# A change to a kernel

A Trainium2 kernel in raw Bass. Each change is traced through the code before it is run; then its result is given, and at the end why.

## The inputs

The reference program's inputs, by name, type and shape:

~~~text
x: float32 [16, 256, 256]
ctx_1024: float32 [16, 256, 256]
L0_xattn_igate_kernel: float32 [768, 4]
L0_xattn_igate_bias: float32 [4]
L0_xattn_fgate_kernel: float32 [768, 4]
L0_xattn_fgate_bias: float32 [4]
L0_xattn_outnorm_scale: float32 [256]
L0_ffn_w_gate: float32 [768, 256]
L0_ffn_w_up: float32 [768, 256]
L0_ffn_w_down: float32 [256, 768]
~~~

## The kernel

This version passes the check below. Parts that the changes do not touch are left out, as marked.

~~~python
from contextlib import ExitStack
import concourse.bass as bass
from concourse import mybir
F32 = mybir.dt.float32
F16 = mybir.dt.float16
I16 = mybir.dt.int16
I32 = mybir.dt.int32
U32 = mybir.dt.uint32
ALU = mybir.AluOpType
ACT = mybir.ActivationFunctionType
AX = mybir.AxisListType
P = 128
BATCH = 16
SEQ = 256
HID = 256
NH = 4
DH = HID // NH
FF = 768
HALVES = SEQ // P
KT = HID // P
UNROLL = 4
PAIR = 2
PAIRS = BATCH // PAIR
# ... lines 24 to 26 left out
SCORES = NH * (SEQ + P)
CH = 512
CHUNKS = BATCH * SEQ // CH
FT = FF // P
SLOT = FT * CH
PAIRC = 2 * CH
# ... lines 33 to 38 stand in the diff
NORM_EPS = 1e-6
TINY = 1e-12
W_UNIT = 4096.0
Q_UNIT = 256.0
NEVER = 1.0e30
def bass_xattn_ffn(nc, x, ctx_nat, ctx_t, gate_w, gate_b, norm_scale, w_gate, w_up, w_down, out):
    x1_dram = nc.dram_tensor("x1_spill", (PAIRS, P, PAIR * HALVES * HID), F32, kind="Internal").ap()
    max_dram = nc.dram_tensor("running_max", (BATCH * NH, SEQ), F32, kind="Internal").ap()
    up_dram = nc.dram_tensor("up_spill", (4, P, SLOT), F32, kind="Internal").ap()
    es = ExitStack()
    with es:
        def sb(name, shape, dt=F32):
            return es.enter_context(nc.sbuf_tensor(name, shape, dt))
        def sem(name):
            return es.enter_context(nc.semaphore(name))
        A_TMP = 8 * SLOT
        A_X = 12 * SLOT
        arena = sb("arena", [P, A_X + BATCH * HALVES * HID])
        def at(off, n):
            return arena[:, off:off + n]
        def at_dyn(off, n):
            return arena[:, bass.ds(off, n)]
# ... lines 61 to 67 left out
        wg_parts = wg_area[:, 0:2 * KT * FF].rearrange("p (i k f) -> p i k f", i=2, k=KT)
        wu_parts = sb("wu_parts", [P, 2, KT, FF], F16)
        wd_parts = sb("wd_parts", [P, 2, FT, HID], F16)
        gates = sb("gates", [P, HALVES, BATCH, GC])
        scale_row = sb("scale_row", [P, HID])
        ident = sb("ident", [P, P])
        tri = sb("tri", [P, P])
        ones = sb("ones", [P, P])
# ... lines 76 to 79 left out
        a_nat = sb("a_nat", [P, HALVES, BATCH * NH])
        floor_nat = sb("floor_nat", [P, HALVES, BATCH * NH])
        run_max = sb("run_max", [BATCH * NH, SEQ])
# ... lines 83 to 93 left out
        xmax = sb("xmax", [P, BATCH])
        gmax = sb("gmax", [P, CHUNKS * FP])
        umax = sb("umax", [P, CHUNKS * FP])
        gsmax = sb("gsmax", [P, CHUNKS * FP])
        omax = sb("omax", [P, CHUNKS * FP])
        red = sb("red", [P, 8])
        allmax = sb("allmax", [P, 8])
        sc = sb("sc", [P, 32])
        q_nat = [at(A_TMP + i * 512, 512) for i in range(2)]
# ... lines 103 to 112 stand in the diff
            at(A_TMP + i * P, P).rearrange("p (s b h) -> p s b h", s=HALVES, b=BATCH) for i in range(7)]
        a_row = at(A_TMP + 1024, SEQ)[0:BATCH * NH, :]
        max_bc = [at(A_TMP + i * 1024, 1024).rearrange("p (h s) -> p h s", h=NH) for i in range(2)]
        max_hi = [at(A_TMP + 2048 + i * 512, 512).rearrange("p (h s) -> p h s", h=NH) for i in range(2)]
        decay = [at(A_TMP + 3072 + i * SCORES, SCORES) for i in range(2)]
        head = [at(A_TMP + 6144 + i * 512, 512) for i in range(2)]
        square = at(A_TMP + 7168, 512)
        xn = [at(A_TMP + 7680 + i * 512, 512) for i in range(2)]
        v_aug = [at(A_TMP + 8704 + i * PAIR * HALVES * NH * VC, PAIR * HALVES * NH * VC)
                 .rearrange("p (b s h c) -> p b s h c", b=PAIR, s=HALVES, h=NH) for i in range(2)]
        x_int = [at(A_TMP + i * 512, 512).bitcast(I16) for i in range(2)]
# ... lines 124 to 133 left out
        def col(i):
            return sc[:, i:i + 1]
        psum = es.enter_context(nc.psum_tensor("psum", [P, 8, CH], F32))
        bank = [psum[:, i, :] for i in range(8)]
# ... lines 138 to 141 left out
        consts_loaded = sem("consts_loaded")
        w_loaded = sem("w_loaded")
        consts_set = sem("consts_set")
        tri_zero = sem("tri_zero")
        ident_zero = sem("ident_zero")
        w_step = sem("w_step")
# ... lines 148 to 153 stand in the diff
        w_hi = sem("w_hi")
        w_parts = sem("w_parts")
        stats_raw = sem("stats_raw")
        stats_done = sem("stats_done")
        rstd_eps = sem("rstd_eps")
        rstd_ready = sem("rstd_ready")
# ... lines 160 to 164 left out
        scores_ready = sem("scores_ready")
        scores_evac = sem("scores_evac")
# ... lines 167 to 187 left out
        m_cs = sem("m_cs")
        m_csc = sem("m_csc")
        m_a = sem("m_a")
        m_at = sem("m_at")
        m_ac = sem("m_ac")
# ... lines 193 to 195 left out
        m_add = sem("m_add")
# ... lines 197 to 273 left out
        ctx_loaded = [sem(f"ctx_loaded{i}") for i in range(BATCH // UNROLL)]
# ... lines 275 to 280 left out
        def due(count):
            return not isinstance(count, int) or count > 0
        def apart(eng, count):
            if not isinstance(count, int):
                eng.sem_inc(passed, 1)
        def over_batches(eng, steps, tail=0):
            for b in range(UNROLL):
                steps(b, b)
            with eng.Fori(1, BATCH // UNROLL) as it:
                for u in range(UNROLL):
                    steps(it * UNROLL + u, u)
            for b in range(BATCH, BATCH + tail):
                steps(b, b % UNROLL)
        def lagging(part, lag, b, u):
            n = b - lag
            if isinstance(b, int) and not 0 <= n < BATCH:
                return
            part(n, (u - lag) % UNROLL)
# ... lines 299 to 306 left out
        def x_of(n, half):
            off = A_X + n * (HALVES * HID) + half * HID
            return at(off, HID) if isinstance(n, int) else at_dyn(off, HID)
        def x_batch(n):
            off = A_X + n * (HALVES * HID)
            return at(off, HALVES * HID) if isinstance(n, int) else at_dyn(off, HALVES * HID)
        def ctx_of(n):
            off = A_CTX + n * (KT * SEQ)
# ... lines 315 to 318 left out
        def chunk_xq(c, part, k):
            o = c * (4 * CH) + part * (2 * CH) + k * CH
            return xq[:, o:o + CH] if isinstance(c, int) else xq[:, bass.ds(o, CH)]
        block = es.enter_context(nc.Block())
        @block.sync
        def _(sp):
            sp.dma_start(gate_w_raw[:, :, :].rearrange("p k g -> p (k g)"), gate_w).then_inc(consts_loaded, 16)
            sp.dma_start(gate_bias[:, :], gate_b.partition_broadcast(P)).then_inc(consts_loaded, 16)
            sp.dma_start(scale_row[:, :], norm_scale.partition_broadcast(P)).then_inc(consts_loaded, 16)
            def x_pair(b):
                off = A_X + b * (HALVES * HID)
# ... lines 330 to 340 stand in the diff
            def load_x(g):
                for p in range(UNROLL // PAIR):
                    if due(g * 16):
# ... lines 344 to 349 stand in the diff
                for i in range(PAIR):
# ... lines 351 to 359 stand in the diff
            sp.wait_ge(m_floor, 1)
            def load_max(n, u):
                if due((n - 1) * 2):
                    sp.wait_ge(exp_done, (n - 1) * 2)
                rows = max_dram[n * NH:(n + 1) * NH, :] if isinstance(n, int) else max_dram[bass.ds(n * NH, NH), :]
                sp.dma_start(max_bc[u % 2].rearrange("p h s -> p (h s)"),
                             rows.rearrange("h s -> (h s)").partition_broadcast(P)).then_inc(max_loaded[u % 2], 16)
            def loads3(g):
# ... lines 368 to 374 stand in the diff
                        store_x1(g - 1, u)
            def store_x1(g, u):
                if isinstance(g, int) and g < 0:
                    return
# ... lines 379 to 385 stand in the diff
                store_x1(BATCH // UNROLL - 1, u)
            for c in range(4):
                sp.wait_ge(umax_done, (c + 1) * FP)
                sp.dma_start(up_dram[c, :, :], at((c + 8) * SLOT, SLOT)).then_inc(up_spilled[c], 16)
            for c in range(4):
                sp.wait_ge(up_spilled[c], 16)
            sp.wait_ge(u_psum, CHUNKS * FP)
            for c in range(4):
                if c >= 2:
                    sp.wait_ge(o_first, c - 1)
                    sp.wait_ge(o_rest, (FP - 1) * (c - 1))
                sp.dma_start(at(O_SLOTS[c + 4] * SLOT, SLOT), up_dram[c, :, :]).then_inc(up_back[c], 16)
            sp.wait_ge(omax_done, CHUNKS * FP)
            def store_y(k):
                sp.wait_ge(yo_ready, (k + 1) * 4)
                sp.dma_start(out[ORDER[k], :, :], y_out[k % 2]).then_inc(y_stored[k % 2], 16)
            for k in range(CHUNKS):
                if due((k - 1) * 4):
                    sp.wait_ge(yo_ready, (k - 1) * 4)
                sp.dma_start(x1_in[k % 2], x1_dram[ORDER[k], :, :]).then_inc(x1_back[k % 2], 16)
# ... lines 406 to 408 left out
            for i in range(2):
                sp.wait_ge(y_stored[i], 16 * CHUNKS // 2)
        @block.gpsimd
        def _(pool):
            pool.memset(ident[:, :], 0.0).then_inc(ident_zero, 1)
            pool.memset(tri[:, :], 1.0).then_inc(tri_zero, 1)
# ... lines 415 to 417 left out
            pool.affine_select(out=ident[:, :], in_=ident[:, :], compare_op=ALU.not_equal, fill=1.0, base=0,
                               pattern=[[-1, P]], channel_multiplier=1)
            pool.wait_ge(tri_zero, 1)
            pool.affine_select(out=tri[:, :], in_=tri[:, :], compare_op=ALU.is_ge, fill=0.0, base=0,
                               pattern=[[1, P]], channel_multiplier=-1).then_inc(consts_set, 1)
            def rstd1(n, v):
                s = v % 2
                pool.wait_ge(stats_done, n + 1)
                apart(pool, n + 1)
                pool.tensor_scalar(rstd[:, s, :, :], mean_var[:, s, :, 1:2], LN_EPS, None, ALU.add).then_inc(rstd_eps, 1)
# ... lines 428 to 442 stand in the diff
                loads = (n // UNROLL + 1) * 32 if isinstance(n, int) else v_count(v)
                pool.wait_ge(v_loaded[p], loads)
                apart(pool, loads)
                mean = gates[:, :, n, 2 * NH:GC] if isinstance(n, int) else gates[:, :, bass.ds(n, 1), 2 * NH:GC].rearrange("p s b h -> p s (b h)")
                pool.tensor_copy(v_aug[p][:, v % PAIR, :, :, DH + 1], mean).then_inc(v_ready, 1)
            def masks(n, v):
                s = v % 2
                loads = (n // 2 + 1) * 16 if isinstance(n, int) else max_count(v)
                pool.wait_ge(max_loaded[s], loads)
                apart(pool, loads)
                pool.affine_select(out=max_hi[s], in_=max_bc[s][:, :, P:SEQ], compare_op=ALU.is_ge, fill=NEVER, base=0,
# ... lines 454 to 466 left out
            def residual(n, v):
# ... lines 468 to 471 left out
                pool.tensor_tensor(h2, h2, scale_row[:, :].unsqueeze(1).broadcast_to([P, HALVES, HID]), ALU.mult).then_inc(ys_ready, 1)
                pool.wait_ge(ys_ready, n + 1)
                apart(pool, n + 1)
                pool.tensor_tensor(x_batch(n), x_batch(n), head[s], ALU.add).then_inc(x1_ready, 1)
            def rstd2(n, v):
# ... lines 477 to 479 left out
                pool.tensor_scalar(rstd[:, s, :, :], mean_var[:, s, :, 1:2], LN_EPS, None, ALU.add).then_inc(rstd2_eps, 1)
# ... lines 481 to 497 left out
            def over_partitions(i, local, everywhere):
                pool.wait_ge(local, 1)
                pool.partition_all_reduce(allmax[:, i:i + 1], red[:, i:i + 1], P, bass.bass_isa.ReduceOp.max).then_inc(everywhere, 1)
# ... lines 501 to 509 left out
            def combine_rest(k, gate_slot, up_slot):
                for j in range(1, FP):
                    pool.wait_ge(gsq_rest, k * (FP - 1) + j)
                    apart(pool, k * (FP - 1) + j)
                    pool.wait_ge(uq_ready, k * FP + (j + 1))
                    apart(pool, k * FP + (j + 1))
                    pool.tensor_tensor(int_pair(up_slot, j), int_pair(gate_slot, j), int_pair(up_slot, j), ALU.mult).then_inc(o_rest, 1)
            combine_rest(0, 4, O_SLOTS[0])
            with pool.Fori(1, 4) as k:
                combine_rest(k, k + 4, k + 8)
            for k in range(4, CHUNKS):
                combine_rest(k, k - 4, O_SLOTS[k])
# ... lines 522 to 533 stand in the diff
                    apart(act, (n - 1) * 2)
                act.activation(c_parts[v % 2][:, 0:KT * SEQ], ctx_of(n), ACT.Copy, scale=col(MUL_C)).then_inc(c_hi, 1)
            def query_high(n, v):
                act.wait_ge(q_trans, n + 1)
                apart(act, n + 1)
                if due((n - 1) * 2):
                    act.wait_ge(scores_ready, (n - 1) * 2)
                    apart(act, (n - 1) * 2)
                act.activation(q_parts[v % 2][:, 0:KT * SEQ], bank[v % 2][:, :], ACT.Copy, scale=Q_UNIT).then_inc(q_hi, 1)
            def evac_gates(n, v):
# ... lines 544 to 547 left out
                act.activation(dst, bank[2][:, 0:HALVES * 2 * GW].rearrange("p (s g) -> p s g", s=HALVES), ACT.Copy).then_inc(gates_evac, 1)
            def evac_scores(n, v):
                for key_half in range(HALVES):
                    width = 2 * (SEQ - key_half * P)
                    act.wait_ge(scores_ready, n * 2 + (key_half + 1))
                    apart(act, n * 2 + (key_half + 1))
                    act.activation(scores_of(n, key_half * NH * SEQ, 2 * width).rearrange("p (i n) -> p i n", i=2),
                                   psum[:, 3 + 2 * key_half:5 + 2 * key_half, 0:width], ACT.Copy,
                                   scale=col(FAC_S)).then_inc(scores_evac, 1)
            def step1(b, u):
                lagging(context_high, 1, b, u)
                lagging(query_high, 1, b, u)
                lagging(evac_gates, 2, b, u)
# ... lines 561 to 574 stand in the diff
            def decays_low(n, v):
                s = v % 2
                act.wait_ge(masked, n + 1)
                apart(act, n + 1)
                if due(n - 1):
                    act.wait_ge(pv_done, n - 1)
                    apart(act, n - 1)
                for h in range(NH):
                    last = act.activation(decay[s][:, place(h) * SEQ:(place(h) + 1) * SEQ], max_bc[s][:, h, :], ACT.Exp,
                                          bias=a_col(0, n, h), scale=-1.0)
# ... lines 585 to 598 left out
            def evac_xnt(n, v):
                act.wait_ge(xnt_psum, n + 1)
                apart(act, n + 1)
                act.activation(scores_of(n, 0, 512), bank[4 + v % 2][:, :], ACT.Copy).then_inc(xnt_ready, 1)
# ... lines 603 to 608 left out
            def quant_x(c):
# ... lines 610 to 614 left out
                act.activation(x_int[0].rearrange("p (k b t) -> p b k t", k=KT, b=PAIR),
                               v.rearrange("p (b n) -> p b n", b=PAIR)[:, :, 0:512].rearrange("p b (k t) -> p b k t", k=KT),
                               ACT.Copy, scale=col(INV_X)).then_inc(xi_ready, 1)
            def evac_proj(psum_sem, evac_sem, c, slot):
                for j in range(FP):
                    act.wait_ge(psum_sem, c * FP + (j + 1))
                    apart(act, c * FP + (j + 1))
                    act.activation(slot_pair(slot, j), bank_pair[j], ACT.Copy).then_inc(evac_sem, 1)
# ... lines 623 to 628 left out
            def gate_chain(c, up_slot):
                for j in range(FP):
                    act.activation(int_pair(c, j), slot_pair(c, j), ACT.Copy, scale=col(INV_G)).then_inc(gq_ready, 1)
                    act.wait_ge(u_psum, c * FP + (j + 1))
                    apart(act, c * FP + (j + 1))
                    act.activation(slot_pair(up_slot, j), bank_pair[j], ACT.Copy).then_inc(u_evac, 1)
# ... lines 635 to 639 left out
                    act.activation(sig[j], int_pair(c, j), ACT.Sigmoid, scale=col(SG)).then_inc(sig_ready, 1)
# ... lines 641 to 647 left out
            def quant(k, gate_slot, up_slot):
                for j in range(FP):
                    if j > 0:
                        g = int_pair(gate_slot, j)
                        act.activation(g, g, ACT.Copy, scale=col(INV_GS)).then_inc(gsq_rest, 1)
                    act.activation(int_pair(up_slot, j), slot_pair(up_slot, j), ACT.Copy, scale=col(INV_U)).then_inc(uq_ready, 1)
# ... lines 654 to 661 left out
            for k in range(CHUNKS):
                for j in range(2):
                    if due(2 * k + j - 1):
                        act.wait_ge(op_ready, 2 * k + j - 1)
                        apart(act, 2 * k + j - 1)
                    act.activation(o_int[j], at(O_SLOTS[k] * SLOT + j * SLOT // 2, SLOT // 2).bitcast(I32), ACT.Copy,
                                   scale=col(INV_O)).then_inc(oi_ready, 1)
# ... lines 669 to 686 stand in the diff
                for k in range(KT):
                    for half in range(HALVES):
                        last = pe.transpose(bank[s][:, k * SEQ + half * P:k * SEQ + (half + 1) * P],
                                            q_nat[s][:, half * HID + k * P:half * HID + (k + 1) * P], ident[:, :])
                last.then_inc(q_trans, 1)
            def gates_and_scores(n, v):
                s = v % 2
                ct, qt = (t[s].rearrange("p (i k t) -> p i k t", i=2, k=KT) for t in (c_parts, q_parts))
                if due(n):
# ... lines 696 to 708 left out
                for key_half in range(HALVES):
                    if due((n - 1) * 2 + (key_half + 1)):
                        pe.wait_ge(scores_evac, (n - 1) * 2 + (key_half + 1))
                    width = SEQ - key_half * P
                    for hp in range(NH // 2):
                        for i, (cp, qp) in enumerate(((0, 0), (0, 1), (1, 0))):
                            for odd in range(2):
                                r = DH * odd
                                last = pe.matmul(bank[3 + 2 * key_half + odd][:, hp * width:(hp + 1) * width],
                                                 ct[r:r + DH, cp, hp, key_half * P:(key_half + 1) * P],
                                                 qt[r:r + DH, qp, hp, key_half * P:SEQ], start=(i == 0), stop=(i == 2))
                    last.then_inc(scores_ready, 1)
            def step1(b, u):
                lagging(transposes, 1, b, u)
# ... lines 723 to 742 stand in the diff
                    pe.wait_ge(v_ready, n + 1)
                    if due(n - 1):
                        pe.wait_ge(head_ready, n - 1)
                pe.wait_ge(c_ready, 2 * n + (half + 1))
                for h in range(NH):
                    o = bank[2 * s + half][:, h * VC:(h + 1) * VC]
                    last = pe.matmul(o, decay[s][:, place(h) * SEQ + half * P:place(h) * SEQ + (half + 1) * P],
                                     v_aug[v // PAIR][:, v % PAIR, 0, h, :], start=True, stop=(half == 0))
                    if half == 1:
                        last = pe.matmul(o, decay[s][:, NH * SEQ + place(h) * P:NH * SEQ + (place(h) + 1) * P],
                                         v_aug[v // PAIR][:, v % PAIR, 1, h, :], start=False, stop=True)
# ... lines 754 to 785 left out
            pe.wait_ge(w_parts, 9)
            pe.wait_ge(xnt_ready, BATCH)
# ... lines 788 to 814 left out
        def _(dve):
            dve.wait_ge(consts_loaded, 48)
            dve.tensor_reduce(red[:, 6:7], gate_w_raw[:, :, :], AX.XY, ALU.max, apply_absolute_value=True).then_inc(gw_max, 1)
            dve.tensor_copy(gate_w_sum[:, KT:2 * KT, :], gate_w_raw[:, 0:KT, :])
            dve.tensor_tensor(gate_w_sum[:, 0:KT, :], gate_w_raw[:, KT:2 * KT, :], gate_w_raw[:, 2 * KT:3 * KT, :],
                              ALU.add).then_inc(gw_sum, 1)
            dve.memset(gate_w_parts[:, :, :], 0.0).then_inc(gw_zero, 1)
# ... lines 822 to 864 stand in the diff
                dve.tensor_reduce(xmax[:, i:i + 1], at(A_CTX + i * n, n), AX.X, ALU.max, apply_absolute_value=True).then_inc(c_max, 1)
            dve.wait_ge(c_max, BATCH // UNROLL)
            dve.tensor_reduce(red[:, 7:8], xmax[:, 0:BATCH // UNROLL], AX.X, ALU.max).then_inc(gc_rowmax, 1)
            dve.wait_ge(gc_allmax, 1)
            dve.tensor_scalar(sc[:, P2_G:P2_C + 1].bitcast(U32), allmax[:, 6:8].bitcast(U32), 0x7F800000, None,
                              ALU.bitwise_and).then_inc(gate_scale_step, 1)
            dve.wait_ge(gate_scale_step, 1)
            dve.tensor_scalar(sc[:, P2_G:P2_C + 1], sc[:, P2_G:P2_C + 1], 2.0 ** -60, None, ALU.max).then_inc(gate_scale_step, 1)
            dve.wait_ge(gate_scale_step, 2)
            dve.reciprocal(sc[:, MUL_G:MUL_C + 1], sc[:, P2_G:P2_C + 1]).then_inc(gate_scale_step, 1)
            dve.wait_ge(gate_scale_step, 3)
            dve.tensor_scalar(sc[:, MUL_G:MUL_C + 1], sc[:, MUL_G:MUL_C + 1], W_UNIT, None, ALU.mult).then_inc(gate_scale_step, 1)
            dve.tensor_scalar(sc[:, FAC_G:FAC_C + 1], sc[:, P2_G:P2_C + 1], 1.0 / W_UNIT, None, ALU.mult).then_inc(gate_scale_step, 1)
# ... lines 878 to 887 left out
            dve.tensor_tensor(gate_w_parts[:, :, GC:GC + 2 * NH], gate_w_sum[:, :, :], gate_w_parts[:, :, 0:2 * NH],
                              ALU.subtract).then_inc(gw_ready, 1)
            reg = [None]
            def stats(n, v):
                s, p = v % 2, v // PAIR
                dve.wait_ge(x_loaded[p], 16 * (n // UNROLL + 1) if isinstance(n, int) else reg[0] * 16 + 16)
# ... lines 894 to 901 left out
            def norm_q(n, v):
# ... lines 903 to 908 left out
            def query_low(n, v):
                s = v % 2
                dve.wait_ge(q_hi, n + 1)
                dve.scalar_tensor_tensor(q_parts[s][:, KT * SEQ:], bank[s][:, :], Q_UNIT, q_parts[s][:, 0:KT * SEQ],
                                         ALU.mult, ALU.subtract).then_inc(qt_ready, 1)
            def context_low(n, v):
                s = v % 2
                dve.wait_ge(c_hi, n + 1)
                dve.scalar_tensor_tensor(c_parts[s][:, KT * SEQ:], ctx_of(n), col(MUL_C), c_parts[s][:, 0:KT * SEQ],
                                         ALU.mult, ALU.subtract).then_inc(c_lo, 1)
            def step1(b, u):
                lagging(norm_q, 1, b, u)
# ... lines 921 to 933 stand in the diff
            dve.wait_ge(m_gsum, 1)
            gates_flat = gates[:, :, :, :].rearrange("p s b g -> p (s b) g")
            dve.tensor_scalar(gate_sum[:, :, 1, 0:2 * NH], gate_sum[:, :, 1, 0:2 * NH], col(FAC_QG), None, ALU.mult).then_inc(m_gq, 1)
            dve.tensor_scalar(gates_flat[:, :, 2 * NH:GC], gate_sum[:, :, 0, 2 * NH:GC], col(FAC_C), None, ALU.mult)
            dve.wait_ge(m_gq, 1)
            dve.scalar_tensor_tensor(gates_flat[:, :, 0:2 * NH], gate_sum[:, :, 0, 0:2 * NH], col(FAC_CG),
                                     gate_sum[:, :, 1, 0:2 * NH], ALU.mult, ALU.add).then_inc(m_gates, 1)
            dve.wait_ge(m_gates, 1)
            bias_bc = lambda i: gate_bias[:, i * NH:(i + 1) * NH].unsqueeze(1).unsqueeze(1).broadcast_to([P, HALVES, BATCH, NH])
            dve.tensor_tensor(fz, gates[:, :, :, NH:2 * NH], bias_bc(1), ALU.add).then_inc(m_fz, 1)
            dve.wait_ge(m_fz, 1)
            dve.tensor_tensor(csum, gates[:, :, :, 0:NH], bias_bc(0), ALU.add).then_inc(m_ib, 1)
# ... lines 946 to 962 stand in the diff
                for half in range(HALVES):
                    o = bank[2 * s + half][:, 0:NH * VC].rearrange("p (h c) -> p h c", h=NH)
                    last = dve.tensor_copy(o_cols[:, s, half * NH:(half + 1) * NH, :], o[:, :, DH:VC])
                last.then_inc(cols_ready, 1)
                dve.wait_ge(cols_ready, n + 1)
                if due(n - 1):
                    dve.wait_ge(x1_ready, n - 1)
                for half in range(HALVES):
                    o = bank[2 * s + half][:, 0:NH * VC].rearrange("p (h c) -> p h c", h=NH)
                    mean = o_cols[:, s, half * NH:(half + 1) * NH, 1:2].broadcast_to([P, NH, DH])
# ... lines 973 to 982 left out
                dve.tensor_scalar(floor_w[:, s, :], floor_n[:, s, :], NORM_EPS, LN_EPS ** 0.5, ALU.add, ALU.mult).then_inc(w_ready, 1)
            def products(n, v, half):
                off, size = ((0, NH * SEQ), (NH * SEQ, NH * P))[half]
                part = decay[v % 2][:, off:off + size]
                dve.wait_ge(exp_done, 2 * n + (half + 1))
                dve.tensor_tensor(part, part, scores_of(n, off, size), ALU.mult).then_inc(c_ready, 1)
            def head_variance(n, v):
# ... lines 990 to 993 left out
                dve.tensor_reduce(sumsq[:, s, :], square.rearrange("p (g c) -> p g c", c=DH), AX.X, ALU.add).then_inc(ssq_ready, 1)
                dve.wait_ge(ssq_ready, n + 1)
                dve.scalar_tensor_tensor(head_var[:, s, :], sumsq[:, s, :], 1.0 / DH, floor_w2[:, s, :],
                                         ALU.mult, ALU.add).then_inc(var_ready, 1)
# ... lines 998 to 1023 left out
            def max_xn(n, v):
                dve.wait_ge(xnt_ready, n + 1)
                dst = xmax[:, n:n + 1] if isinstance(n, int) else xmax[:, bass.ds(n, 1)]
                dve.tensor_reduce(dst, scores_of(n, 0, 512), AX.X, ALU.max, apply_absolute_value=True).then_inc(xmax_ready, 1)
# ... lines 1028 to 1037 left out
            def partition_max(i, src, name):
                dve.tensor_reduce(red[:, i:i + 1], src, AX.X, ALU.max).then_inc(name, 1)
            dve.wait_ge(xmax_ready, BATCH)
            partition_max(1, xmax[:, :], red_x)
            dve.wait_ge(all_x, 1)
            dve.tensor_scalar(col(SX), allmax[:, 1:2], 1.0 / QMAX16, TINY, ALU.mult, ALU.max).then_inc(sx0, 1)
            dve.wait_ge(sx0, 1)
            dve.reciprocal(col(INV_X), col(SX)).then_inc(inv_x, 1)
            dve.tensor_tensor(col(CG), col(SX), col(WFAC), ALU.mult).then_inc(sx1, 1)
            dve.wait_ge(sx1, 1)
            dve.wait_ge(x1_stored, 16 * PAIRS)
            def split_x(c):
# ... lines 1050 to 1055 left out
                dve.tensor_tensor(view(1), x_int[0], view(0), ALU.subtract).then_inc(xq_ready, 1)
            def max_proj(evac, table, slot_of, done):
                def f(c):
                    for j in range(FP):
# ... lines 1060 to 1062 left out
                        dve.tensor_reduce(dst, slot_pair(slot_of(c), j), AX.X, ALU.max, apply_absolute_value=True).then_inc(done, 1)
# ... lines 1064 to 1073 left out
            dve.tensor_tensor(col(SG), allmax[:, 2:3], col(CG), ALU.mult).then_inc(g_scale_step, 1)
            dve.wait_ge(g_scale_step, 1)
            dve.tensor_scalar(col(SG), col(SG), 1.0 / QMAX16, TINY, ALU.mult, ALU.max).then_inc(g_scale_step, 1)
            dve.wait_ge(g_scale_step, 2)
            dve.reciprocal(col(INV_G), col(SG)).then_inc(g_scale_step, 1)
# ... lines 1079 to 1081 left out
            def max_gs(c, j):
# ... lines 1083 to 1085 left out
                dve.tensor_reduce(dst, int_pair(c, j), AX.X, ALU.max, apply_absolute_value=True).then_inc(gsmax_done, 1)
            def gate_chain(c, up_slot):
                for j in range(FP):
# ... lines 1089 to 1091 left out
                    dve.tensor_reduce(dst, slot_pair(up_slot, j), AX.X, ALU.max, apply_absolute_value=True).then_inc(umax_done, 1)
# ... lines 1093 to 1106 left out
            dve.tensor_reduce(red[:, 3:4], gsmax[:, :], AX.X, ALU.max).then_inc(red_gs, 1)
            dve.tensor_reduce(red[:, 4:5], umax[:, :], AX.X, ALU.max).then_inc(red_u, 1)
            dve.wait_ge(all_gs, 1)
            dve.tensor_tensor(col(SGS), allmax[:, 3:4], col(SGK), ALU.mult).then_inc(gs_scale_step, 1)
            dve.wait_ge(gs_scale_step, 1)
            dve.tensor_scalar(col(SGS), col(SGS), 1.0 / QMAX16, TINY, ALU.mult, ALU.max).then_inc(gs_scale_step, 1)
            dve.wait_ge(gs_scale_step, 2)
            dve.reciprocal(col(INV_GS), col(SGS)).then_inc(gs_scale_step, 1)
# ... lines 1115 to 1118 left out
            dve.tensor_tensor(col(SU), allmax[:, 4:5], col(CG), ALU.mult).then_inc(u_scale_step, 1)
            dve.wait_ge(u_scale_step, 1)
            dve.tensor_scalar(col(SU), col(SU), 1.0 / QMAX16, TINY, ALU.mult, ALU.max).then_inc(u_scale_step, 1)
            dve.wait_ge(u_scale_step, 2)
            dve.reciprocal(col(CU), col(SU)).then_inc(u_scale_step, 1)
# ... lines 1124 to 1127 left out
            def max_o(k, j, slot):
# ... lines 1129 to 1134 left out
                dve.tensor_reduce(dst, int_pair(slot, j), AX.X, ALU.max, apply_absolute_value=True).then_inc(omax_done, 1)
# ... lines 1136 to 1156 left out
            dve.tensor_tensor(col(SO), allmax[:, 5:6], col(SGU), ALU.mult).then_inc(o_scale_step, 1)
            dve.wait_ge(o_scale_step, 1)
            dve.tensor_scalar(col(SO), col(SO), 1.0 / QMAX16, TINY, ALU.mult, ALU.max).then_inc(o_scale_step, 1)
            dve.wait_ge(o_scale_step, 2)
            dve.reciprocal(col(CO), col(SO)).then_inc(o_scale_step, 1)
            dve.wait_ge(o_scale_step, 3)
            dve.tensor_tensor(col(INV_O), col(CO), col(SGU), ALU.mult).then_inc(inv_o, 1)
            dve.tensor_tensor(col(SO_), col(SO), col(WFAC), ALU.mult).then_inc(co_ready, 1)
            dve.wait_ge(co_ready, 1)
            def split_o(n, v):
                for j in range(2):
# ... lines 1168 to 1170 left out
                    hi, lo = (o_parts[v][:, (i * FT + 3 * j) * CH:(i * FT + 3 * j + 3) * CH] for i in range(2))
                    dve.tensor_copy(hi, o_int[j]).then_inc(o_hi, 1)
                    dve.wait_ge(o_hi, 2 * n + (j + 1))
                    dve.tensor_tensor(lo, o_int[j], hi, ALU.subtract).then_inc(op_ready, 1)
            def finish(n, v, count):
# ... lines 1176 to 1178 left out
                for t in range(4):
                    dve.wait_ge(y_psum, 4 * n + (t + 1))
                    sl = slice(t * HID, (t + 1) * HID)
                    dve.scalar_tensor_tensor(y_out[v][:, sl], bank[t][:, 0:HID], col(SO_), x1_in[v][:, sl],
                                             ALU.mult, ALU.add).then_inc(yo_ready, 1)
# ... lines 1184 to 1221 left out
~~~

## The check

Each version is built for the chip and then run in the instruction-level simulator with its race detector on. The run must end, and the outputs must be finite and agree with the reference within bounds. A version can fail by a data race, a semaphore race, a deadlock, NaN or inf, wrong values, a read of memory that it has not written, or a refusal by the build. The simulator fills memory that was never written with NaN and refuses most reads of bytes that still belong to an earlier tile.

## Change 1, to the kernel above

~~~diff
--- before.py
+++ after.py
@@ -33,6 +33,8 @@
 FP = FT // 2
 BLOCK = 32
 STRIPS = 3 * FF * HID // (P * HID)
+W_PARTS = BATCH - UNROLL
+W_PART = STRIPS * HID // W_PARTS
 QMAX16 = 2.0 ** 15 - 1.0
 QMAX4 = 7.0
 LN_EPS = 1e-5
@@ -103,10 +105,12 @@
         q_parts = [at(A_TMP + 1024 + i * 512, 512).bitcast(F16) for i in range(2)]
         c_parts = [at(A_TMP + 2048 + i * 512, 512).bitcast(F16) for i in range(2)]
         gates_raw = at(A_TMP + 3072, HALVES * BATCH * 2 * GW).rearrange("p (s b g) -> p s b g", s=HALVES, b=BATCH)
-        w_nat = at(A_TMP, STRIPS * HID)
-        w_int = at(A_TMP + STRIPS * HID, STRIPS * HID // 2).bitcast(I16)
-        w_tmp = [at(A_TMP + STRIPS * HID * 3 // 2 + i * 512, 512) for i in range(2)]
-        block_max, block_s, block_inv = [at(A_TMP + 8192 + i * STRIPS * 8, STRIPS * 8) for i in range(3)]
+        w_int = at(A_TMP + 5376, W_PART // 2).bitcast(I16)
+        block_max = at(A_TMP + 5568, STRIPS * HID // BLOCK)
+        block_s, block_inv = [at(A_TMP + 5712 + i * W_PART // BLOCK, W_PART // BLOCK) for i in range(2)]
+        w_tmp = [at(A_TMP + 6144 + i * 512, 512) for i in range(2)]
+        A_W = A_TMP + 7680
+        w_nat = at(A_W, STRIPS * HID)
         gate_sum = at(A_TMP + 4608, HALVES * BATCH * 2 * GC).rearrange("p (b i g) -> p b i g", i=2, g=GC)
         A_CTX = BATCH * (SCORES - KT * SEQ)
         fz, fabs, fexp, fln, lf, csum, eneg = [
@@ -148,6 +152,8 @@
         w_rowmax = sem("w_rowmax")
         w_allmax = sem("w_allmax")
         w_dq = sem("w_dq")
+        w_scale_step = sem("w_scale_step")
+        w_rounded = sem("w_rounded")
         w_fac = sem("w_fac")
         w_tr = sem("w_tr")
         w_sc = sem("w_sc")
@@ -330,11 +336,6 @@
                 return at(off, PAIR * HALVES * HID) if isinstance(b, int) else at_dyn(off, PAIR * HALVES * HID)
             def dram_pair(t, pair):
                 return t[pair, :, :] if isinstance(pair, int) else t[bass.ds(pair, 1), :, :].rearrange("a p n -> (a p) n")
-            for i, w in enumerate((w_gate, w_up)):
-                sp.dma_start(w_nat[:, i * FT * HID:(i + 1) * FT * HID].rearrange("p (s k) -> p s k", k=HID),
-                             w.rearrange("(s p) k -> p s k", p=P)).then_inc(w_loaded, 16)
-            sp.dma_start(w_nat[:, 2 * FT * HID:].rearrange("p (r k) -> p r k", k=FF),
-                         w_down.rearrange("(r p) k -> p r k", p=P)).then_inc(w_loaded, 16)
             for i in range(BATCH // UNROLL):
                 n = UNROLL * KT * SEQ
                 sp.dma_start(at(A_CTX + i * n, n), ctx_t[i, :, :]).then_inc(ctx_loaded[i], 16)
@@ -344,6 +345,11 @@
                         sp.wait_ge(x_loaded[p], g * 16)
                     sp.dma_start(x_pair(g * UNROLL + p * PAIR), dram_pair(x, g * (UNROLL // PAIR) + p)).then_inc(x_loaded[p], 16)
             load_x(0)
+            for i, w in enumerate((w_gate, w_up)):
+                sp.dma_start(w_nat[:, i * FT * HID:(i + 1) * FT * HID].rearrange("p (s k) -> p s k", k=HID),
+                             w.rearrange("(s p) k -> p s k", p=P)).then_inc(w_loaded, 16)
+            sp.dma_start(w_nat[:, 2 * FT * HID:].rearrange("p (r k) -> p r k", k=FF),
+                         w_down.rearrange("(r p) k -> p r k", p=P)).then_inc(w_loaded, 16)
             with sp.Fori(1, BATCH // UNROLL) as g:
                 load_x(g)
             def load_v(pair, p):
@@ -351,9 +357,6 @@
                     sp.dma_start(v_aug[p][:, i, :, :, 0:DH],
                                  dram_pair(ctx_nat, pair)[:, i * HALVES * HID:(i + 1) * HALVES * HID]
                                  .rearrange("p (s h c) -> p s h c", s=HALVES, h=NH)).then_inc(v_loaded[p], 16)
-            sp.wait_ge(w_parts, 9)
-            for p in range(2):
-                load_v(p, p)
             sp.wait_ge(m_scan, 1)
             sp.dma_start(max_dram, run_max[:, :]).then_inc(m_max_stored, 16)
             sp.wait_ge(m_max_stored, 16)
@@ -368,7 +371,7 @@
                 for u in range(UNROLL):
                     n = g * UNROLL + u
                     load_max(n, u)
-                    if u % PAIR == 0 and not isinstance(g, int):
+                    if u % PAIR == 0:
                         sp.wait_ge(pv_done, n - 2)
                         load_v(g * (UNROLL // PAIR) + u // PAIR, u // PAIR)
                     if u % PAIR == 1:
@@ -379,7 +382,13 @@
                 n = g * UNROLL + u
                 sp.wait_ge(x1_ready, n + 1)
                 sp.dma_start(dram_pair(x1_dram, g * (UNROLL // PAIR) + u // PAIR), x_pair(n - 1)).then_inc(x1_stored, 16)
-            loads3(0)
+            for u in range(2):
+                load_max(u, u)
+            sp.wait_ge(w_parts, 9)
+            for p in range(2):
+                load_v(p, p)
+            for u in range(2, UNROLL):
+                load_max(u, u)
             with sp.Fori(1, BATCH // UNROLL) as g:
                 loads3(g)
             for u in range(1, UNROLL, PAIR):
@@ -428,15 +437,15 @@
                 pool.wait_ge(rstd_eps, n + 1)
                 apart(pool, n + 1)
                 pool.tensor_tensor(rstd[:, s, :, 0], rstd[:, s, :, 0], minus_half[:, 0:HALVES], ALU.pow).then_inc(rstd_ready, 1)
-            pool.wait_ge(w_rowmax, 1)
-            pool.partition_all_reduce(allmax[:, 0:1], red[:, 0:1], P, bass.bass_isa.ReduceOp.max).then_inc(w_allmax, 1)
             pool.wait_ge(gw_max, 1)
             pool.wait_ge(gc_rowmax, 1)
             pool.partition_all_reduce(allmax[:, 6:8], red[:, 6:8], P, bass.bass_isa.ReduceOp.max).then_inc(gc_allmax, 1)
+            over_batches(pool, lambda b, u: lagging(rstd1, 0, b, u), 0)
+            pool.wait_ge(w_rowmax, 1)
+            pool.partition_all_reduce(allmax[:, 0:1], red[:, 0:1], P, bass.bass_isa.ReduceOp.max).then_inc(w_allmax, 1)
             pool.wait_ge(w_parts, 9)
             for i in range(2):
                 pool.memset(v_aug[i][:, :, :, :, DH:DH + 1], 1.0)
-            over_batches(pool, lambda b, u: lagging(rstd1, 0, b, u), 0)
             pool.wait_ge(m_floor, 1)
             def v_means(n, v):
                 p = v // PAIR
@@ -522,12 +531,6 @@
             over_partitions(5, red_o, all_o)
         @block.scalar
         def _(act):
-            act.wait_ge(w_fac, 1)
-            for r in range(9):
-                act.wait_ge(w_tr, r + 1)
-                if due(r - 1):
-                    act.wait_ge(w_parts, r - 1)
-                act.activation(w_tmp[r % 2], bank[7 - 7 * (r % 2)][:, :], ACT.Copy, scale=col(WMUL)).then_inc(w_sc, 1)
             def context_high(n, v):
                 if due((n - 1) * 2):
                     act.wait_ge(scores_ready, (n - 1) * 2)
@@ -561,14 +564,24 @@
                 lagging(evac_scores, 2, b, u)
             act.wait_ge(gc_fac2, 1)
             over_batches(act, step1, 2)
+            def scale_weights(r):
+                act.wait_ge(w_tr, r + 1)
+                if due(r - 1):
+                    act.wait_ge(w_parts, r - 1)
+                act.activation(w_tmp[r % 2], bank[7 - 7 * (r % 2)][:, :], ACT.Copy, scale=col(WMUL)).then_inc(w_sc, 1)
             act.wait_ge(m_fz, 1)
             act.activation(fabs, fz, ACT.Abs).then_inc(m_abs, 1)
             act.wait_ge(m_abs, 1)
             act.activation(fexp, fabs, ACT.Exp, scale=-1.0).then_inc(m_exp, 1)
             act.wait_ge(m_exp, 1)
             act.activation(fln, fexp, ACT.Ln, bias=1.0).then_inc(m_ln, 1)
+            act.wait_ge(w_fac, 1)
+            for r in range(2):
+                scale_weights(r)
             act.wait_ge(m_add, 1)
             act.activation(floor_nat[:, :, :], eneg.rearrange("p s b h -> p s (b h)"), ACT.Exp, scale=-1.0).then_inc(m_floor, 1)
+            for r in range(2, 9):
+                scale_weights(r)
             def a_col(half, n, h):
                 return a_nat[:, half, n * NH + h:n * NH + h + 1] if isinstance(n, int) else \
                     a_nat[:, half, bass.ds(n * NH + h, 1)]
@@ -669,18 +682,6 @@
         @block.tensor
         def _(pe):
             pe.wait_ge(consts_set, 1)
-            pe.wait_ge(w_dq, 1)
-            for r in range(9):
-                if due(r - 1):
-                    pe.wait_ge(w_sc, r - 1)
-                for i in range(2):
-                    for j in range(2):
-                        if r < 6:
-                            src = w_nat[:, ((r // 3) * 6 + 2 * (r % 3) + j) * HID + i * P:][:, 0:P]
-                        else:
-                            src = w_nat[:, 12 * HID + j * FF + (2 * (r - 6) + i) * P:][:, 0:P]
-                        last = pe.transpose(bank[7 - 7 * (r % 2)][:, (2 * i + j) * P:(2 * i + j + 1) * P], src, ident[:, :])
-                last.then_inc(w_tr, 1)
             def transposes(n, v):
                 s = v % 2
                 pe.wait_ge(q_ready, n + 1)
@@ -723,20 +724,36 @@
                 lagging(gates_and_scores, 2, b, u)
             pe.wait_ge(gw_ready, 1)
             over_batches(pe, step1, 2)
+            def transpose_weights(r):
+                if due(r - 1):
+                    pe.wait_ge(w_sc, r - 1)
+                for i in range(2):
+                    for j in range(2):
+                        if r < 6:
+                            src = w_nat[:, ((r // 3) * 6 + 2 * (r % 3) + j) * HID + i * P:][:, 0:P]
+                        else:
+                            src = w_nat[:, 12 * HID + j * FF + (2 * (r - 6) + i) * P:][:, 0:P]
+                        last = pe.transpose(bank[7 - 7 * (r % 2)][:, (2 * i + j) * P:(2 * i + j + 1) * P], src, ident[:, :])
+                last.then_inc(w_tr, 1)
+            pe.wait_ge(w_dq, W_PARTS)
+            for r in range(2):
+                transpose_weights(r)
             pe.wait_ge(m_lf, 1)
             lfv = lf.rearrange("p s b h -> p s (b h)")
             C = BATCH * NH
-            pe.matmul(bank[0][:, 0:C], tri[:, :], lfv[:, 0, :], start=True, stop=True)
-            pe.matmul(bank[0][:, C:2 * C], tri[:, :], lfv[:, 1, :], start=True, stop=False)
-            pe.matmul(bank[0][:, C:2 * C], ones[:, :], lfv[:, 0, :], start=False, stop=True).then_inc(m_cs, 1)
+            pe.matmul(bank[1][:, 0:C], tri[:, :], lfv[:, 0, :], start=True, stop=True)
+            pe.matmul(bank[1][:, C:2 * C], tri[:, :], lfv[:, 1, :], start=True, stop=False)
+            pe.matmul(bank[1][:, C:2 * C], ones[:, :], lfv[:, 0, :], start=False, stop=True).then_inc(m_cs, 1)
             pe.wait_ge(m_a, 1)
             for half in range(HALVES):
-                last = pe.transpose(bank[1][0:C, half * P:(half + 1) * P], a_nat[:, half, :], ident[:, :])
+                last = pe.transpose(bank[2][0:C, half * P:(half + 1) * P], a_nat[:, half, :], ident[:, :])
             last.then_inc(m_at, 1)
             pe.wait_ge(m_scan, 1)
             for half in range(HALVES):
-                last = pe.transpose(bank[2][:, half * C:(half + 1) * C], run_max[:, half * P:(half + 1) * P], ident[0:C, 0:C])
+                last = pe.transpose(bank[1][:, half * C:(half + 1) * C], run_max[:, half * P:(half + 1) * P], ident[0:C, 0:C])
             last.then_inc(m_mt, 1)
+            for r in range(2, 9):
+                transpose_weights(r)
             def weighted_sum(n, v, half):
                 s = v % 2
                 if half == 0:
@@ -822,43 +839,6 @@
             dve.wait_ge(gw_zero, 1)
             for h in range(NH):
                 dve.memset(gate_w_parts[(h % 2) * DH:(h % 2 + 1) * DH, h // 2, 2 * NH + h:2 * NH + h + 1], 1.0 / DH)
-            dve.wait_ge(w_loaded, 48)
-            w3 = w_nat.rearrange("p (b k) -> p b k", k=BLOCK)
-            dve.tensor_reduce(block_max[:, :], w3, AX.X, ALU.max, apply_absolute_value=True).then_inc(w_step, 1)
-            dve.wait_ge(w_step, 1)
-            dve.tensor_reduce(red[:, 0:1], block_max[:, :], AX.X, ALU.max).then_inc(w_rowmax, 1)
-            dve.tensor_scalar(block_s[:, :], block_max[:, :], 1.0 / QMAX4, TINY, ALU.mult, ALU.max).then_inc(w_step, 1)
-            dve.wait_ge(w_step, 2)
-            dve.reciprocal(block_inv[:, :], block_s[:, :]).then_inc(w_step, 1)
-            dve.wait_ge(w_step, 3)
-            s_bc = block_s[:, :].unsqueeze(2).broadcast_to([P, STRIPS * 8, BLOCK])
-            wi3 = w_int.rearrange("p (b k) -> p b k", k=BLOCK)
-            inv_bc = block_inv[:, :].unsqueeze(2).broadcast_to([P, STRIPS * 8, BLOCK])
-            dve.tensor_tensor(w3, w3, inv_bc, ALU.mult).then_inc(w_step, 1)
-            dve.wait_ge(w_step, 4)
-            dve.tensor_copy(w_int, w_nat).then_inc(w_step, 1)
-            dve.wait_ge(w_step, 5)
-            dve.tensor_tensor(w3, wi3, s_bc, ALU.mult).then_inc(w_dq, 1)
-            dve.wait_ge(w_allmax, 1)
-            dve.tensor_scalar(sc[:, WP2:WP2 + 1].bitcast(U32), allmax[:, 0:1].bitcast(U32), 0x7F800000, None, ALU.bitwise_and).then_inc(w_step, 1)
-            dve.wait_ge(w_step, 6)
-            dve.tensor_scalar(col(WP2), col(WP2), 2.0 ** -100, None, ALU.max).then_inc(w_step, 1)
-            dve.wait_ge(w_step, 7)
-            dve.reciprocal(col(CO), col(WP2)).then_inc(w_step, 1)
-            dve.wait_ge(w_step, 8)
-            dve.tensor_scalar(col(WMUL), col(CO), W_UNIT, None, ALU.mult)
-            dve.tensor_scalar(col(WFAC), col(WP2), 1.0 / W_UNIT, None, ALU.mult).then_inc(w_fac, 1)
-            for r in range(9):
-                dve.wait_ge(w_sc, r + 1)
-                t4 = w_tmp[r % 2].rearrange("p (i n) -> p i n", i=2)
-                if r < 6:
-                    w = (wg_parts, wu_parts)[r // 3]
-                    hi, lo = (w[:, i, :, 2 * (r % 3) * P:(2 * (r % 3) + 2) * P] for i in range(2))
-                else:
-                    hi, lo = (wd_parts[:, i, 2 * (r - 6):2 * (r - 6) + 2, :] for i in range(2))
-                dve.tensor_copy(hi, t4).then_inc(w_hi, 1)
-                dve.wait_ge(w_hi, r + 1)
-                dve.tensor_tensor(lo, t4, hi, ALU.subtract).then_inc(w_parts, 1)
             for i in range(BATCH // UNROLL):
                 n = UNROLL * KT * SEQ
                 dve.wait_ge(ctx_loaded[i], 16)
@@ -921,13 +901,65 @@
                 lagging(stats, 0, b, u)
                 lagging(context_low, 1, b, u)
                 lagging(query_low, 1, b, u)
+            def part_of(t, off, size):
+                return at_dyn(off + t * size, size)
+            def blocks(t):
+                return t.rearrange("p (b k) -> p b k", k=BLOCK)
+            def of_blocks(t):
+                return t.unsqueeze(2).broadcast_to([P, W_PART // BLOCK, BLOCK])
+            def block_scales(t):
+                bm = part_of(t, A_TMP + 5568, W_PART // BLOCK)
+                dve.wait_ge(w_step, t * 4 + 1)
+                dve.tensor_scalar(block_s, bm, 1.0 / QMAX4, TINY, ALU.mult, ALU.max).then_inc(w_step, 1)
+            def step_with_weights(b, u):
+                t = b - UNROLL
+                w = part_of(t, A_W, W_PART)
+                lagging(norm_q, 1, b, u)
+                dve.tensor_reduce(part_of(t, A_TMP + 5568, W_PART // BLOCK), blocks(w), AX.X, ALU.max,
+                                  apply_absolute_value=True).then_inc(w_step, 1)
+                lagging(stats, 0, b, u)
+                block_scales(t)
+                lagging(context_low, 1, b, u)
+                dve.wait_ge(w_step, t * 4 + 2)
+                dve.reciprocal(block_inv, block_s).then_inc(w_step, 1)
+                lagging(query_low, 1, b, u)
+                dve.wait_ge(w_step, t * 4 + 3)
+                dve.tensor_tensor(blocks(w), blocks(w), of_blocks(block_inv), ALU.mult).then_inc(w_step, 1)
+                dve.wait_ge(w_step, t * 4 + 4)
+                apart(dve, t * 4 + 4)
+                dve.tensor_copy(w_int, w).then_inc(w_rounded, 1)
+                dve.wait_ge(w_rounded, t + 1)
+                dve.tensor_tensor(blocks(w), blocks(w_int), of_blocks(block_s), ALU.mult).then_inc(w_dq, 1)
             for b in range(UNROLL):
                 step1(b, b)
+            dve.wait_ge(w_loaded, 48)
             with dve.Fori(1, BATCH // UNROLL) as it:
                 reg[0] = it
                 for u in range(UNROLL):
-                    step1(it * UNROLL + u, u)
+                    step_with_weights(it * UNROLL + u, u)
+            dve.wait_ge(w_dq, W_PARTS)
+            dve.tensor_reduce(red[:, 0:1], block_max, AX.X, ALU.max).then_inc(w_rowmax, 1)
             step1(BATCH, 0)
+            dve.wait_ge(w_allmax, 1)
+            dve.tensor_scalar(sc[:, WP2:WP2 + 1].bitcast(U32), allmax[:, 0:1].bitcast(U32), 0x7F800000, None, ALU.bitwise_and).then_inc(w_scale_step, 1)
+            dve.wait_ge(w_scale_step, 1)
+            dve.tensor_scalar(col(WP2), col(WP2), 2.0 ** -100, None, ALU.max).then_inc(w_scale_step, 1)
+            dve.wait_ge(w_scale_step, 2)
+            dve.reciprocal(col(CO), col(WP2)).then_inc(w_scale_step, 1)
+            dve.wait_ge(w_scale_step, 3)
+            dve.tensor_scalar(col(WMUL), col(CO), W_UNIT, None, ALU.mult)
+            dve.tensor_scalar(col(WFAC), col(WP2), 1.0 / W_UNIT, None, ALU.mult).then_inc(w_fac, 1)
+            def split_weights(r):
+                dve.wait_ge(w_sc, r + 1)
+                t4 = w_tmp[r % 2].rearrange("p (i n) -> p i n", i=2)
+                if r < 6:
+                    w = (wg_parts, wu_parts)[r // 3]
+                    hi, lo = (w[:, i, :, 2 * (r % 3) * P:(2 * (r % 3) + 2) * P] for i in range(2))
+                else:
+                    hi, lo = (wd_parts[:, i, 2 * (r - 6):2 * (r - 6) + 2, :] for i in range(2))
+                dve.tensor_copy(hi, t4).then_inc(w_hi, 1)
+                dve.wait_ge(w_hi, r + 1)
+                dve.tensor_tensor(lo, t4, hi, ALU.subtract).then_inc(w_parts, 1)
             dve.wait_ge(gates_evac, BATCH)
             raw = gates_raw.rearrange("p s b (i j g) -> p (s b) i j g", i=2, j=2)
             dve.tensor_tensor(gate_sum[:, :, :, :], raw[:, :, :, 0, :], raw[:, :, :, 1, :], ALU.add).then_inc(m_gsum, 1)
@@ -946,17 +978,20 @@
             dve.wait_ge(m_ln, 1)
             flat = lambda t: t.rearrange("p s b h -> p (s b h)")
             dve.scalar_tensor_tensor(flat(lf), flat(fz), 0.0, flat(fln), ALU.min, ALU.subtract).then_inc(m_lf, 1)
+            split_weights(0)
             dve.wait_ge(m_cs, 1)
             dve.wait_ge(m_ib, 1)
-            dve.tensor_copy(flat(eneg), bank[0][:, 0:P]).then_inc(m_csc, 1)
+            dve.tensor_copy(flat(eneg), bank[1][:, 0:P]).then_inc(m_csc, 1)
             dve.wait_ge(m_csc, 1)
             dve.tensor_tensor(a_nat[:, :, :].rearrange("p s c -> p (s c)"), flat(csum), flat(eneg), ALU.subtract).then_inc(m_a, 1)
             dve.wait_ge(m_at, 1)
-            dve.tensor_copy(a_row, bank[1][0:BATCH * NH, 0:SEQ]).then_inc(m_ac, 1)
+            dve.tensor_copy(a_row, bank[2][0:BATCH * NH, 0:SEQ]).then_inc(m_ac, 1)
             dve.wait_ge(m_ac, 1)
             dve.tensor_tensor_scan(run_max[:, :], a_row, a_row, -3.0e38, ALU.max, ALU.max).then_inc(m_scan, 1)
             dve.wait_ge(m_mt, 1)
-            dve.tensor_tensor(flat(eneg), flat(eneg), bank[2][:, 0:P], ALU.add).then_inc(m_add, 1)
+            dve.tensor_tensor(flat(eneg), flat(eneg), bank[1][:, 0:P], ALU.add).then_inc(m_add, 1)
+            for r in range(1, 9):
+                split_weights(r)
             def head_center(n, v):
                 s = v % 2
                 dve.wait_ge(pv_done, n + 1)
~~~

### Trace

1. The hunks in order:
   - The constants give W_PARTS = 12 and W_PART = 4608 // 12 = 384.
   - The arena offsets of `w_int`, `block_max`, `block_s`, `block_inv`, `w_tmp` and `w_nat` move.
   - Semaphores `w_scale_step` and `w_rounded` are new.
   - On sync, the weight DMAs go behind `load_x(0)`, `load_v` goes behind the first two `load_max`, and `loads3(0)` is unrolled.
   - On gpsimd, the `w_allmax` reduction and the `w_parts` wait go behind `rstd1`.
   - On scalar, the weight scaling moves into the middle phase.
   - On PE, the weight transposes move there too, and the middle banks 0, 1, 2 become 1, 2, 1.
   - On DVE, quantization is spread over the loop trips, and the splits are spread over the middle phase.

2. Space. SLOT = 3072, so A_TMP = 24576 and A_X = 36864, a window of 12288. In phase 1 it holds `q_nat` 0..1024, `q_parts` ..2048, `c_parts` ..3072, `gates_raw` ..4608 (the view with j=2 and g=12 makes GW 24), and `gate_sum` 4608..5376 (2·16·2·12 = 768). The new pieces are `w_int` 5376..5568, `block_max` ..5712, `block_s` ..5724, `block_inv` ..5736, `w_tmp` 6144..7168 and `w_nat` 7680..12288. Does `w_nat` run into x? It ends exactly at A_X. The context area ends at 16384 + 8192 = 24576, which is A_TMP. Nothing printed for phase 1 overlaps.

3. Weight loading. SP issues three loads with no wait before them (`due(0)` is false in `load_x(0)`). DVE has `dve.wait_ge(w_loaded, 48)` after prologue batches 0..3 and before the loop. 48 is all three increments, so `w_nat` is written before its first read.

4. The DVE trips. At it=1, u=0: b=4, t=0, and `w` covers w_nat 0..384. The reduce makes `w_step` 1, `block_scales` waits 1 and makes 2, the reciprocal waits 2 and makes 3, the product waits 3 and makes 4, and the copy waits 4 and makes `w_rounded` 1. The last product waits for that. A middle trip, t=5, waits 21 to 24 and `w_rounded` 6. The last, t=11, waits 45 to 48 and 12, and covers 4224..4608. Block slices are 12 wide, ending at 144. Every read after write has a wait, which the Trainium skill's Vector engine page requires even on one engine.

5. Is the shared scratch overwritten too early? `block_s` is rewritten in trip t+1 while trip t's final product reads it. `block_scales` first waits for trip t+1's reduce, issued after that product. The skill's tensor engine page calls the ScalarE and VectorE queues strict FIFO, so the product is finished by then. `block_inv` and `w_int` are rewritten behind still later waits. Closed.

6. Are the phase 1 steps kept in order? `step_with_weights` runs norm_q, stats, context_low, query_low with the same lags as `step1`. `reg[0]` is set before use, and `step1(BATCH, 0)` still drains batch 15. `t` is an expression on the loop register, and `at_dyn` takes such offsets already. `apart(dve, ...)` only increments `passed`.

7. Maximum and scale. After `w_dq` 12 DVE reduces `block_max` to `red[:, 0:1]`. Pool reaches `w_rowmax` only after all of `rstd1`. Can DVE's `step1(BATCH)` wait on pool while pool waits on DVE? norm_q(15) needs pool's rstd of batch 15, which needs stats(15), already issued in the loop; `w_rowmax` is incremented before `step1(BATCH)`. No cycle. The `w_scale_step` chain 1, 2, 3 is complete before `w_fac`.

8. PE banks. Phase 1 uses 0 and 1 for queries, 2 for gates, 3 to 6 for scores. r=0 goes to bank 7, unused there. r=1 goes to bank 0, last read for batch 14 by `query_high` and `query_low`. query_low(14) runs in trip b=15 before that trip's `w_dq`, and it had waited `q_hi`. PE waits `w_dq` 12, so both reads are done.

9. Middle banks. `m_cs` goes to bank 1, last read by query_low(15). PE waits `m_lf`, which DVE issues after that. Scalar's read of bank 1 precedes it through `q_hi`. Bank 2 is taken after `m_a`, which follows `gates_evac` 16. The second use of bank 1 comes after `m_scan`, behind the `m_csc` copy. Scalar may be reading banks 7 and 0 meanwhile, and these are different banks. The DVE reads were changed to match: `eneg` from bank 1, `a_row` from bank 2, the sum from bank 1.

10. Weight ring. r=2 on PE waits `w_sc` 1 and r=8 waits `w_sc` 7, so the bank's earlier reader has finished. On scalar r=2 waits `w_parts` 1 and r=8 waits 7, protecting `w_tmp[0]`. The nine splits are 0 and then 1..8, giving `w_parts` 9.

11. Deadlock in the middle? Scalar: `m_ln`, `w_fac`, r=0 and 1, `m_add`, floor, r=2..8. DVE: `w_fac`, gates, `m_lf`, split 0, `m_cs` through `m_add`, splits 1..8. PE: r=0 and 1, `m_lf`, the `m` steps, r=2..8. Split 0 needs `w_sc` 1, which needs r=0 on PE (before `m_lf`) and `w_fac`. After split 0, `m_add` needs only PE and DVE. r=2 then finds `w_sc` 1 and `w_parts` 1 set. The chain advances.

12. SP. It waits `m_scan`, stores the maxima, waits `m_floor`, loads maxima 0 and 1, waits `w_parts` 9, loads v for both pairs, then runs load_max(2) behind `exp_done` 2. Scalar reaches the exponentials after scale 8 and does not depend on v for them; `masked` for batch 0 needs max load 0, already issued, and pool passes `w_parts` 9 and `m_floor` first. Loads of v for later pairs in `loads3` (g≥1) keep `pv_done`. Dropping `not isinstance(g, int)` is harmless, since only register g remains.

13. Reuse of the window. `max_bc` 0..2048 is loaded after `m_floor`, behind the last read of `eneg`; `lf` and `a_row` were read earlier in that chain. `v_aug` 8704..10816 lies in `w_nat`; both its DMA and the memset wait `w_parts` 9, behind transpose 8. `decay` 3072..6144 covers `w_int` and the block scratch, and scalar's `w_fac` wait puts those DVE uses behind it. `head` 6144..7168 covers `w_tmp`, last read by split 8. Its writer is partly left out, but `residual` work follows `w_parts` 9 on pool, and on DVE `head_center` waits `cols_ready`, raised by a copy behind its own splits.

14. Forecast. No printed line leaves an access open or a wait unmet. The riskiest new access is the r=1 weight transpose into bank 0 after the query phase, closed by `pe.wait_ge(w_dq, W_PARTS)`; the reuse of `w_nat` by `v_aug` is closed by `w_parts` 9. What remains is register pressure or builder behaviour with the dynamic waits, on which the Trainium skill does not say. The expectation is a pass.

Verdict before the run: it passes the check (chance of passing: 82 in 100).

### Result

The version passed the check.

## Why change 1 passed

A near version failed with a data race:

~~~text
PsumBankConflict: PSUM bank conflict (core 0): Activation READ(psum) and the earlier PE WRITE(psum) both use PSUM bank 6, partitions 0-31, and nothing orders them: the earlier instruction is PE instruction #708 and engine Activation is only synchronized with PE instructions through #704.
Prior Instruction I-2277 :  PE Matmult out=[dt.float32@psum_set+3456:[[4096, 128], [1, 128]]] in=[dt.float32@ident_set:[[128, 128], [1, 128]], dt.float32@arena_set+32640:[[45056, 128], [1, 128]]] start_tensor_calc=True stop_tensor_calc=True is_transpose=True tile_size=(128, 128) tile_position=(0, 0)  update:S[w_tr]++1
[cut]
~~~

From that version to this one:

~~~diff
--- before.py
+++ after.py
@@ -569,5 +569,5 @@
                 if due(r - 1):
                     act.wait_ge(w_parts, r - 1)
-                act.activation(w_tmp[r % 2], bank[6 + r % 2][:, :], ACT.Copy, scale=col(WMUL)).then_inc(w_sc, 1)
+                act.activation(w_tmp[r % 2], bank[7 - 7 * (r % 2)][:, :], ACT.Copy, scale=col(WMUL)).then_inc(w_sc, 1)
             act.wait_ge(m_fz, 1)
             act.activation(fabs, fz, ACT.Abs).then_inc(m_abs, 1)
@@ -734,5 +734,5 @@
                         else:
                             src = w_nat[:, 12 * HID + j * FF + (2 * (r - 6) + i) * P:][:, 0:P]
-                        last = pe.transpose(bank[6 + r % 2][:, (2 * i + j) * P:(2 * i + j + 1) * P], src, ident[:, :])
+                        last = pe.transpose(bank[7 - 7 * (r % 2)][:, (2 * i + j) * P:(2 * i + j + 1) * P], src, ident[:, :])
                 last.then_inc(w_tr, 1)
             pe.wait_ge(w_dq, W_PARTS)
@@ -742,14 +742,14 @@
             lfv = lf.rearrange("p s b h -> p s (b h)")
             C = BATCH * NH
-            pe.matmul(bank[0][:, 0:C], tri[:, :], lfv[:, 0, :], start=True, stop=True)
-            pe.matmul(bank[0][:, C:2 * C], tri[:, :], lfv[:, 1, :], start=True, stop=False)
-            pe.matmul(bank[0][:, C:2 * C], ones[:, :], lfv[:, 0, :], start=False, stop=True).then_inc(m_cs, 1)
+            pe.matmul(bank[1][:, 0:C], tri[:, :], lfv[:, 0, :], start=True, stop=True)
+            pe.matmul(bank[1][:, C:2 * C], tri[:, :], lfv[:, 1, :], start=True, stop=False)
+            pe.matmul(bank[1][:, C:2 * C], ones[:, :], lfv[:, 0, :], start=False, stop=True).then_inc(m_cs, 1)
             pe.wait_ge(m_a, 1)
             for half in range(HALVES):
-                last = pe.transpose(bank[1][0:C, half * P:(half + 1) * P], a_nat[:, half, :], ident[:, :])
+                last = pe.transpose(bank[2][0:C, half * P:(half + 1) * P], a_nat[:, half, :], ident[:, :])
             last.then_inc(m_at, 1)
             pe.wait_ge(m_scan, 1)
             for half in range(HALVES):
-                last = pe.transpose(bank[2][:, half * C:(half + 1) * C], run_max[:, half * P:(half + 1) * P], ident[0:C, 0:C])
+                last = pe.transpose(bank[1][:, half * C:(half + 1) * C], run_max[:, half * P:(half + 1) * P], ident[0:C, 0:C])
             last.then_inc(m_mt, 1)
             for r in range(2, 9):
@@ -982,13 +982,13 @@
             dve.wait_ge(m_cs, 1)
             dve.wait_ge(m_ib, 1)
-            dve.tensor_copy(flat(eneg), bank[0][:, 0:P]).then_inc(m_csc, 1)
+            dve.tensor_copy(flat(eneg), bank[1][:, 0:P]).then_inc(m_csc, 1)
             dve.wait_ge(m_csc, 1)
             dve.tensor_tensor(a_nat[:, :, :].rearrange("p s c -> p (s c)"), flat(csum), flat(eneg), ALU.subtract).then_inc(m_a, 1)
             dve.wait_ge(m_at, 1)
-            dve.tensor_copy(a_row, bank[1][0:BATCH * NH, 0:SEQ]).then_inc(m_ac, 1)
+            dve.tensor_copy(a_row, bank[2][0:BATCH * NH, 0:SEQ]).then_inc(m_ac, 1)
             dve.wait_ge(m_ac, 1)
             dve.tensor_tensor_scan(run_max[:, :], a_row, a_row, -3.0e38, ALU.max, ALU.max).then_inc(m_scan, 1)
             dve.wait_ge(m_mt, 1)
-            dve.tensor_tensor(flat(eneg), flat(eneg), bank[2][:, 0:P], ALU.add).then_inc(m_add, 1)
+            dve.tensor_tensor(flat(eneg), flat(eneg), bank[1][:, 0:P], ALU.add).then_inc(m_add, 1)
             for r in range(1, 9):
                 split_weights(r)
~~~

The easiest break is the first weight transpose, r=0, because PE starts it right after `pe.wait_ge(w_dq, W_PARTS)`. That wait orders PE behind DVE, and behind ScalarE only as far as DVE itself had waited for it (`q_hi` of batch 14). ScalarE may still be in `evac_scores(15)`, which reads banks 5 and 6 for its second key half; PE itself has waited `scores_evac` only up to 30, batch 14. The line that keeps it right is `bank[7 - 7 * (r % 2)]`: r=0 takes bank 7, which no printed query-phase line touches. r=1 takes bank 0, whose last readers, `query_high(14)` and `query_low(14)`, lie behind `w_dq` 12.

The near version wrote `bank[6 + r % 2]`, so r=0 took bank 6. The message fits: output offset 3456 is 6·512 + 384, the fourth transpose, and input offset 32640 is `A_W` (32256) + 384, its source. That is #708, with `w_tr`. Activation was synchronized through #704, likely the last score matmul before those four transposes. The Activation read is likely `evac_scores(15)`, key half 1.

With bank 0 now in the weight ring, the cumulative sums and the two transposes after them moved from banks 0, 1, 2 to banks 1, 2, 1. The rule is in the message and the Trainium skill's PSUM page: two engines on one bank and quadrant need an order.

The trace in hindsight. The forecast was right. Step 8 decided it: scores hold banks 3 to 6, r=0 uses bank 7, and r=1's bank 0 is finished by `w_dq` 12. Step 9 closes the matching move of the middle banks. Step 14 ranked r=1 as riskiest, while the near version failed at r=0; step 8 had covered that bank too. Step 5 infers completion from FIFO queues, and step 13 rests partly on left-out `head` code. The pass settles both for the simulator, along with the register and builder doubt in step 14; a run on a chip is not run.

To carry over. When PE work is moved up behind a wait on one engine, list for each PSUM bank it writes the last reader on every other engine, and check that the wait also covers that reader.
